# A change to a kernel

A Trainium2 kernel in raw Bass. Each change is traced through the code before it is run; then its result is given, and at the end why.

## The inputs

From the reference program:

~~~python
kernel_name = 'mk_gnn_ffn_d1_gnn_r32_d356f4'
~~~

The reference program's inputs, by name, type and shape:

~~~text
x: float32 [10000, 512]
src: int32 [10000]
dst: int32 [10000]
L0_gnn_W_self: float32 [3, 512, 512]
L0_gnn_W_neigh: float32 [3, 512, 512]
L0_gnn_b: float32 [3, 512]
L0_ffn_Wg: float32 [512, 8]
L0_ffn_W1: float32 [8, 512, 64]
L0_ffn_b1: float32 [8, 64]
L0_ffn_W2: float32 [8, 64, 512]
L0_ffn_b2: float32 [8, 512]
L0_ffn_ln_g: float32 [512]
L0_ffn_ln_b: float32 [512]
L0_ffn_out_g: float32 [512]
L0_ffn_out_b: float32 [512]
~~~

## The kernel

This version passes the check below. Parts that the changes do not touch are left out, as marked.

~~~python
from contextlib import ExitStack
import concourse.bass as bass
from concourse import mybir
ALU = mybir.AluOpType
ACT = mybir.ActivationFunctionType
AX = mybir.AxisListType
F32 = mybir.dt.float32
F16 = mybir.dt.float16
BF16 = mybir.dt.bfloat16
I32 = mybir.dt.int32
U32 = mybir.dt.uint32
P = 128
N = 10000
E = 10000
D = 512
KC = D // P
LAYERS = 3
EXPERTS = 8
HIDDEN = 64
EPT = P - 1
T = -(-E // EPT)
TN = -(-N // P)
NLAST = N - (TN - 1) * P
NP_, NF = 80, N // 80
# ... lines 25 to 27 left out
STEP_EDGES = 4
STEP_INFO = STEP_EDGES + 20
STEP_SLOTS = 28
STEP_SCATTER = 48
STEP_TABLES = 71
NODES_A_STEP = 7
# ... lines 34 to 39 stand in the diff
CARRY = 2.0 ** 14
WUP = 2.0 ** 12
LN_UP = 2.0 ** 10
H_UP = 2.0 ** 14
FF_UP = 2.0 ** 5
CONF_UP = 2.0 ** 6
# ... lines 46 to 51 left out
class Tile:
    def __init__(self, t, run=0):
        self.t, self.run = t, run
    def __add__(self, n):
        return Tile(self.t + n, self.run)
    @property
    def n(self):
        return self.t + self.run * T
    @property
    def own(self):
        return Tile(self.t)
    def slot(self, ring):
        return self.t % ring
    @property
    def group(self):
        return self.t // GROUP
    @property
    def place(self):
        return self.t % GROUP
    @property
    def ends_group(self):
        return self.place == GROUP - 1 or self.t == T - 1
    def landed(self, ring):
        before = self.run * ((T + ring - 1 - self.t % ring) // ring)
        return 16 * (self.t // ring + 1 + before)
def run_steps(tiles, stages, begin, end, run=0):
    for step in range(begin, end):
        for off, f in stages:
            if 0 <= step + off < tiles:
                f(Tile(step + off, run))
# ... lines 82 to 88 stand in the diff
    for a, b in zip(cuts, cuts[1:]):
# ... lines 90 to 96 stand in the diff
class NaturalSems:
    def __init__(self, sem):
        self.x = [sem(f"p0_x{i}") for i in range(X_RING)]
        self.ys = [sem(f"p0_ys{i}") for i in range(2)]
        self.s2 = [sem(f"p0_s2{i}") for i in range(2)]
        self.r = sem("p0_stats")
# ... lines 103 to 109 left out
        self.ht = sem("p0_ht")
        self.y = sem("p0_y")
        self.yhi = sem("p0_yhi")
        self.ylo = sem("p0_ylo")
        self.sp = sem("p0_own")
        self.sev = sem("p0_self")
class SlotSems:
    def __init__(self, sem):
# ... lines 118 to 122 left out
        self.s2 = [sem(f"s2{i}") for i in range(2)]
# ... lines 124 to 136 left out
        self.ht = sem("ht")
        self.y = sem("y")
        self.yhi = sem("yhi")
        self.ylo = sem("ylo")
        self.sp = sem("own")
        self.sev = sem("self")
class FfnSems:
    def __init__(self, sem):
        self.out = [sem(f"f3_out{i}") for i in range(2)]
        self.x2 = sem("f3_x2")
# ... lines 147 to 155 left out
        self.xlo = sem("f3_xlo")
# ... lines 157 to 172 left out
        self.hs = sem("f3_hs")
        self.fhi = sem("f3_fhi")
        self.flo = sem("f3_flo")
        self.down = sem("f3_down")
# ... lines 177 to 181 left out
        self.prior = [sem(f"f3_prior{i}") for i in range(2)]
        self.o = sem("f3_o")
def build(nc, x, src, dst, W_self, W_neigh, b, Wg, W1, b1, W2, b2, ln_g, ln_b, out_g, out_b, out):
    with ExitStack() as ctx:
# ... lines 186 to 191 left out
        def dram(name, shape, dt):
            return nc.dram_tensor(name, shape, dt)
        Yd = [dram(f"y_rows{l}", [N, 2 * D], F16) for l in range(LAYERS)]
# ... lines 195 to 198 left out
        NAMES = ["n0", "s0", "n1", "s1", "n2", "s2", "w1", "w2"]
        WT = {n: sb(f"w_{n}", [P, 2, KC, D], F16) for n in NAMES}
        wg16 = sb("wg16", [P, KC, 2 * EXPERTS], F16)
        b2s = sb("b2s", [P, D], F16)
        spread = sb("spread", [P, D], F16)
        iden_up = sb("iden_up", [P, P], F16)
        raw = sb("raw", [P, 2, KC, D])
        sq = sb("sq", [P, KC, D])
# ... lines 207 to 214 left out
        wgr = sb("wgr", [P, KC, EXPERTS])
        wgs = sb("wgs", [P, KC, EXPERTS])
        bgb = sb("bgb", [P, EXPERTS])
        b2r = sb("b2r", [6 * EXPERTS, D])
        b2h = sq[0:6 * EXPERTS, 3, 0:D // 2].bitcast(F16)
        sqb2 = sb("sqb2", [EXPERTS, D], BF16)
        sqw = sq[:, 0:2, :].rearrange("p c n -> p (c n)").bitcast(BF16).rearrange("p (c n) -> p c n", c=KC)
# ... lines 222 to 224 left out
        gcol = sb("gcol", [P, KC])
        bcol = sb("bcol", [P, KC])
        bmat = sb("bmat", [P, KC, P])
# ... lines 228 to 230 left out
        iden16 = sb("iden16", [P, P], F16)
# ... lines 232 to 235 left out
        iota16 = sb("iota16", [P, P], F16)
# ... lines 237 to 251 left out
        area = sb("area", [P, 12288])
        G = [sb(f"G{i}", [P, 2 * D], F16) for i in range(2)]
        G += [area[:, 22 * D + D * i:23 * D + D * i].bitcast(F16) for i in range(GRING - 2)]
        Sm = [sb(f"Sm{i}", [P, P], F16) for i in range(GRING)]
        Sl = [sb(f"Sl{i}", [P, D]) for i in range(2)]
        X = [sb(f"X{i}", [P, D]) for i in range(2)]
        R = [sb(f"R{i}", [P, D]) for i in range(2)]
        RR = [sb(f"RR{i}", [P, D]) for i in range(2)]
        junk = sb("junk", [P, D])
        HH = [sb(f"HH{i}", [P, 2, D], F16) for i in range(2)]
        HT = [sb(f"HT{i}", [P, 2, KC, P], F16) for i in range(2)]
        YB = [sb(f"YB{i}", [P, 2 * D], F16) for i in range(2)]
# ... lines 264 to 269 left out
        minus = sb("minus", [P, P], F16)
        c2row = sb("c2row", [P, P], F16)
        b1s = sb("b1s", [P, D], F16)
        b1h = sq[0:2, 3, 0:D // 2].bitcast(F16)
        psA = [ps(f"psA{i}", [P, D]) for i in range(2)]
        psT = [ps(f"psT{i}", [P, 2, KC, P], F16) for i in range(2)]
        psY = [ps(f"psY{i}", [P, D]) for i in range(2)]
        psS = [ps(f"psS{i}", [P, D]) for i in range(2)]
# ... lines 278 to 307 left out
        def view(at, parts, n, dt=F32):
            v = area[0:parts, at:at + n]
            return v if dt is F32 else v.bitcast(dt)
# ... lines 311 to 335 left out
        M_OF = {"n0": (W_neigh, 0), "s0": (W_self, 0), "n1": (W_neigh, 1), "s1": (W_self, 1),
                "n2": (W_neigh, 2), "s2": (W_self, 2)}
        C = {n: i for i, n in enumerate(NAMES)}
# ... lines 339 to 343 left out
        ph = [NaturalSems(sem), slot_sems, slot_sems, slot_sems]
        f3 = FfnSems(sem)
        XR = [area[:, 16 * D + D * i:16 * D + D * (i + 1)] for i in range(X_RING)]
        def ring(at, n):
            return [area[:, at + D * i:at + D * (i + 1)] for i in range(n)]
# ... lines 349 to 351 left out
        Z = ring(20 * D, 2)
        rawf = raw.rearrange("p a c n -> p (a c n)")
        OUT = [rawf[:, D * i:D * (i + 1)] for i in range(2)]
        FH = [rawf[:, D * (2 + i):D * (3 + i)].bitcast(F16).rearrange("p (a n) -> p a n", a=2) for i in range(2)]
        HS = [rawf[:, D * (4 + i):D * (5 + i)] for i in range(2)]
        HTR = []
# ... lines 358 to 363 stand in the diff
            at = late_at[0]
            late_at[0] = at + n
            v = late[0:parts, at:at + n]
            return v if dt is F32 else v.bitcast(dt)
        mvb = lt(4 * GROUP).rearrange("p (i t two) -> p i t two", i=2, two=2)
        vvb = lt(4 * GROUP).rearrange("p (i t two) -> p i t two", i=2, two=2)
# ... lines 370 to 380 left out
        phb = lt(GROUP, F16).rearrange("p (t k) -> p t k", k=2)
        plb = lt(2 * GROUP).rearrange("p (t k) -> p t k", k=2)
        W128 = lt(GROUP * P, F16).rearrange("p (i t n) -> p i t n", i=2, t=GROUP)
        WTT = [lt(P // 2, F16) for i in range(4)]
        zr = sb("zr", [P, 2])
        zv = sb("zv", [P, 2])
        zm = sb("zm", [P, 2, 2])
        st6b = sb("st6b", [P, 6])
        psX = psT[0]
        psWT = psT[1].rearrange("p a c n -> p (a c n)")
        psG = psA[1]
# ... lines 392 to 404 stand in the diff
            def load_weight(m):
                name = NAMES[m]
                if m >= 2:
                    sp.wait_ge(s_wlo, m - 1)
                    sp.wait_ge(s_whi, m - 1)
                to = raw[:, m % 2, :, :]
                if name == "w1":
                    for c in range(KC):
                        sp.dma_start(to[:, c, :].rearrange("p (e h) -> p e h", e=EXPERTS),
                                     W1[:, c * P:(c + 1) * P, :].rearrange("e p h -> p e h")).then_inc(s_wload[m % 2], 16)
                elif name == "w2":
                    w2f = W2.rearrange("e h d -> (e h) d")
                    for c in range(KC):
                        sp.dma_start(to[:, c, :], w2f[c * P:(c + 1) * P, :]).then_inc(s_wload[m % 2], 16)
                else:
                    w, l = M_OF[name]
                    for c in range(KC):
# ... lines 422 to 441 left out
            s = ph[0]
            def load_x(t):
                after(sp, s.rr, (t + (1 - X_RING)).n)
                rows = P if not (t.t == TN - 1) else NLAST
                i = t.slot(X_RING)
                sp.dma_start(XR[i][0:rows, :], x[bass.ds(t.t * P, rows), :]).then_inc(s.x[i], 16)
            def table_starts():
                sp.wait_ge(s_infoz, 2)
                sp.dma_start(info.rearrange("(p k) two -> p (k two)", p=NP_), zero).then_inc(s_tinit, 16)
                sp.dma_start(table.rearrange("(p k) two -> p k two", p=T), tinit).then_inc(s_tinit, 16)
            def store(t):
                rows = P if not (t.t == TN - 1) else NLAST
# ... lines 454 to 491 stand in the diff
            slot_limit = pool.alloc_register("slot_limit")
            pool.reg_mov(node_limit, N - 1)
            pool.reg_mov(slot_limit, SLOTS - 1)
            n = [0]
            def link(ins):
# ... lines 497 to 517 left out
            def columns(index, value, to, limit, rows, i, at, count):
                for k in range(at, at + count):
                    pool.indirect_dma_start(
                        to[:, :], bass.IndirectOffsetOnAxis(ap=index[0:rows, k:k + 1], axis=0),
                        value[0:rows, k, :], None, bounds_check=limit, oob_is_err=False).then_inc(s_sc[i], 16)
# ... lines 523 to 527 left out
            s = ph[0]
# ... lines 529 to 545 left out
            def slot_columns(t):
                g = t + -STEP_SCATTER
                i = t.slot(2)
                pool.wait_ge(s_sc[i], (g + -2).landed(2) * 4 + 640)
# ... lines 550 to 556 left out
            run_plan(TN, [(4, dev0)],
                     [(WSTEP(m) + 2, largest_norm, m) for m in range(N_FIRST, len(NAMES))]
                     + [(STEP_GATE + 2, largest_norm, CG), (STEP_EDGES, edge_columns_in, None), (STEP_INFO, info_done, None),
                        (STEP_SCATTER, slot_columns_in, None), (STEP_SCATTER + 20, slot_columns_done, None)],
                     [(STEP_EDGES, STEP_INFO, info_columns), (STEP_SCATTER, STEP_SCATTER + 20, slot_columns)])
            pool.wait_ge(s_tables, 1)
            for l in (1, 2, 3):
                s = ph[l]
                last = ph[l - 1]
# ... lines 566 to 573 stand in the diff
                    pool.indirect_dma_start(G[i][:, :], None, Yd[l - 1][:, :],
                                            bass.IndirectOffsetOnAxis(ap=srcT[:, t.t:t.t + 1], axis=0),
                                            bounds_check=node_limit, oob_is_err=False).then_inc(s.g[i], 16)
                def by_node(t, s=s, l=l):
# ... lines 578 to 583 stand in the diff
                    to, frm = (Sl[i], Sd0) if l == 1 else (X[i], x)
                    pool.indirect_dma_start(to[:, :], None, frm[:, :],
                                            bass.IndirectOffsetOnAxis(ap=pinT[:, t.t:t.t + 1], axis=0),
                                            bounds_check=node_limit, oob_is_err=False
                                            ).then_inc((s.x if l == 1 else s.xg)[i], 16)
                def norm(t, s=s, l=l):
# ... lines 590 to 593 left out
                def put_y(t, s=s, l=l):
                    i = t.slot(2)
                    pool.wait_ge(s.yhi, (t + 1).n)
                    pool.wait_ge(s.ylo, (t + 1).n)
                    pool.indirect_dma_start(Yd[l][:, :], bass.IndirectOffsetOnAxis(ap=poutT[:, t.t:t.t + 1], axis=0),
                                            YB[i][:, :], None, bounds_check=node_limit, oob_is_err=False
                                            ).then_inc(s.ys[i], 16)
# ... lines 601 to 607 stand in the diff
                t = t.own
                if not t.ends_group:
                    return
                g, k = t.group, t.place + 1
                i = g % 2
# ... lines 613 to 616 left out
            def norm3(t):
# ... lines 618 to 620 left out
                after(pool, f3.x2, (o + -1).n)
# ... lines 622 to 633 left out
            def put_out(t):
# ... lines 635 to 637 left out
                if t.t == 0:
                    for k in range(2):
                        pool.wait_ge(f3.prior[k], 16 * ((TN + 1 - k) // 2))
# ... lines 641 to 643 left out
            run_tiles(T, [(7, gather), (5, by_node), (4, norm3), (3, pow_of_group), (-9, zr_of),
# ... lines 645 to 648 left out
        def _(act):
# ... lines 650 to 662 left out
            def weight_hi(m):
                act.wait_ge(s_scale, m + 1)
                act.activation(WT[NAMES[m]][:, 0, :, :], raw[:, m % 2, :, :], ACT.Copy, scale=ups[:, m:m + 1]
                               ).then_inc(s_whi, 1)
            def gate_squares():
                act.wait_ge(s_wgain, 2)
                act.wait_ge(s_cn, 8)
                act.activation(sqw[:, 0, 0:KC * EXPERTS].rearrange("p (c e) -> p c e", c=KC), wgs[:, :, :], ACT.Square
# ... lines 671 to 673 left out
            s = ph[0]
            def hi0(t):
# ... lines 676 to 678 left out
                act.activation(HH[i][:, 0, :], R[i][:, :], ACT.Copy, scale=LN_UP).then_inc(s.hhi, 1)
            def yhi(t, l):
                i = t.slot(2)
                s = ph[l]
                act.wait_ge(s.y, (t + 1).n)
                if t.t >= 2:
                    act.wait_ge(s.ys[i], (t + -2).landed(2))
                k = Y_LN / (WUP * LN_UP) if l == 0 else Y_H / (WUP * H_UP)
                act.activation(YB[i][:, 0:D], psY[i][:, :], ACT.Copy, scale=k).then_inc(s.yhi, 1)
# ... lines 688 to 695 stand in the diff
                     + [(WSTEP(m), squares, m) for m in rest] + [(STEP_GATE, gate_squares, None)])
            def carry_hi(t, l):
                s = ph[l]
                i, nxt = t.slot(2), t + 1
                if t.t == T - 1:
                    return
                act.wait_ge(s.agg, (t + 1).n)
                o = nxt.slot(GRING)
                act.wait_ge(s.g[o], nxt.landed(GRING))
                act.activation(G[o][0:1, 0:D], psA[0 if l == 3 else i][0:1, :], ACT.Copy, scale=1.0 / CARRY
                               ).then_inc(s.chi, 1)
            def relu(t, l):
                s = ph[l]
# ... lines 709 to 712 left out
                else:
                    after(act, f3.x2, (t.own + -1).n)
                act.activation(RR[i][:, :], R[i][:, :], ACT.Relu).then_inc(s.rr, 1)
            def hhi(t, l):
                s = ph[l]
# ... lines 718 to 721 left out
                act.activation(HH[i][:, 0, :], RR[i][:, :], ACT.Copy, scale=scl[:, i:i + 1]).then_inc(s.hhi, 1)
            def first_carry(l):
                act.wait_ge(ph[l].g[0], Tile(0, l - 1).landed(GRING))
                act.activation(G[0][0:1, :], G[0][0:1, :], ACT.Copy, scale=0.0).then_inc(ph[l].c0, 1)
            for l in (1, 2):
                first_carry(l)
                run_tiles(T, [(2, lambda t, l=l: hhi(t, l)), (0, lambda t, l=l: yhi(t, l)),
                                      (3, lambda t, l=l: carry_hi(t, l)), (3, lambda t, l=l: relu(t, l))], l - 1)
            first_carry(3)
            def carry_rest_in(t):
# ... lines 732 to 735 left out
                act.activation(G[o][0:1, D:2 * D], psA[0][0:1, :], ACT.Copy, scale=1.0 / CARRY
                               ).then_inc(ph[3].clo, 1)
            def sum_squares3(t):
                i = t.slot(2)
                act.wait_ge(ph[3].rr, (t + 1).n)
                after(act, f3.ssf, (t.own + -1).n)
                act.activation(junk[:, :], RR[i][:, :], ACT.Square, accum_out=ss[:, i:i + 1]).then_inc(ph[3].dv2, 1)
            def xn(t):
# ... lines 744 to 746 left out
                after(act, f3.xlo, (t + -1).n)
                act.activation(XN[i], X2[t.slot(X2_RING)], ACT.Identity, bias=nbb[:, g, t.place:t.place + 1],
                               scale=pwb[:, g, t.place, 0:1]).then_inc(f3.xn, 1)
            def xhi(t):
# ... lines 751 to 754 left out
                act.activation(HH[i][:, 0, :], XN[i], ACT.Copy).then_inc(f3.xhi, 1)
            def txc(t):
                t = t.own
                act.wait_ge(f3.tx, (t + 1).n)
                after(act, f3.down, (t + (1 - FFN_RING)).n)
                act.activation(HTR[t.slot(FFN_RING)], psX[:, :, :, :], ACT.Copy).then_inc(f3.txc, 1)
# ... lines 761 to 768 left out
            def weights_in(t):
# ... lines 770 to 772 left out
                after(act, f3.down, (t + -3).n)
                act.activation(WTT[i][:, :], psWT[:, 0:P], ACT.Copy).then_inc(f3.wtt, 1)
            def gelu(t):
# ... lines 776 to 778 left out
                after(act, f3.hs, (t + -1).n)
                c = C["w1"]
                act.activation(GEL[i], psH[:, :], ACT.Gelu_apprx_tanh, scale=downs[:, c:c + 1]).then_inc(f3.gel, 1)
            def fhi(t):
                t = t.own
                i = t.slot(2)
                act.wait_ge(f3.hs, (t + 1).n)
                after(act, f3.down, (t + -1).n)
                act.activation(FH[i][:, 0, :], HS[i], ACT.Copy).then_inc(f3.fhi, 1)
            run_tiles(T, [(4, lambda t: carry_hi(t, 3)), (-2, txc), (-8, fhi), (4, lambda t: relu(t, 3)),
# ... lines 789 to 791 left out
        def _(dve):
# ... lines 793 to 865 left out
            def bias_columns():
                dve.wait_ge(s_bload, 16 * 15)
                for c in range(KC):
# ... lines 869 to 876 left out
            def weight_lo(m):
                dve.wait_ge(s_scale, m + 1)
                dve.wait_ge(s_whi, m + 1)
                parts = WT[NAMES[m]]
# ... lines 881 to 884 left out
            def gain():
# ... lines 886 to 891 left out
                for c in range(KC):
                    link(dve.tensor_scalar(w[:, c, :], w[:, c, :], gcol[:, c:c + 1], None, ALU.mult))
                dve.tensor_scalar(small[:, 0:1], ones[:, 0:1], 1.0, None, ALU.mult).then_inc(s_wgain, 1)
            def gate_gain():
                for c in range(KC):
# ... lines 897 to 914 left out
            def bias1_parts():
# ... lines 916 to 920 left out
                link(dve.tensor_scalar(sq[0:2, 0, :], b1b[0:2, :], ups[0:2, c1:c1 + 1], LN_UP / CARRY, ALU.mult, ALU.mult))
                link(dve.tensor_copy(b1h, sq[0:2, 0, :]))
                link(dve.tensor_tensor(sq[0:2, 1, :], sq[0:2, 0, :], b1h, ALU.subtract))
                link(dve.tensor_scalar(sq[0:2, 2, :], b1h, iden[0:2, 0:1], None, ALU.mult))
                link(dve.scalar_tensor_tensor(b1s[0:2, :], sq[0:2, 1, :], iden[0:2, 1:2], sq[0:2, 2, :], ALU.mult, ALU.add))
            def last_scales():
# ... lines 927 to 936 left out
                for name in ("s1", "s2"):
                    c = C[name]
                    link(dve.tensor_scalar(downs[:, c:c + 1], downs[:, c:c + 1], 1.0 / H_UP, None, ALU.mult))
            def bias2_parts():
                rows = 6 * EXPERTS
                at = slice(FINAL, FINAL + 1)
                row_no = iota_i[0:rows, 3 * P - 1:3 * P].bitcast(U32)
# ... lines 944 to 949 left out
                link(dve.tensor_scalar(spread[0:rows, :].rearrange("p (e h) -> p e h", e=EXPERTS),
                                       iota_row[0:rows, 0:EXPERTS].unsqueeze(2).to_broadcast([rows, EXPERTS, HIDDEN]),
                                       expert_no[:, 0:1], rowmask[:, 0:1], ALU.is_equal, ALU.mult))
                link(dve.tensor_scalar(b2h, b2r[:, :], ups[0:rows, at], None, ALU.mult))
                lo48 = sq[0:rows, 1, :]
                hi48 = sq[0:rows, 2, :]
                link(dve.scalar_tensor_tensor(lo48, b2r[:, :], ups[0:rows, at], b2h, ALU.mult, ALU.subtract))
                link(dve.tensor_scalar(hi48, b2h, rowmask[:, 0:1], None, ALU.mult))
                link(dve.tensor_scalar(small[0:rows, 4:5], rowmask[:, 0:1], -1.0, 1.0, ALU.mult, ALU.add))
                link(dve.scalar_tensor_tensor(b2s[0:rows, :], lo48, small[0:rows, 4:5], hi48, ALU.mult, ALU.add))
# ... lines 960 to 965 left out
            s = ph[0]
            def stats0(t):
                i = t.slot(X_RING)
                dve.wait_ge(s.x[i], t.landed(X_RING))
# ... lines 970 to 977 left out
            def norm0(t):
# ... lines 979 to 984 left out
            def lo0(t):
                i = t.slot(2)
                dve.wait_ge(s.hhi, (t + 1).n)
                dve.wait_ge(s.rr, (t + 1).n)
                dve.scalar_tensor_tensor(HH[i][:, 1, :], R[i][:, :], LN_UP, HH[i][:, 0, :], ALU.mult, ALU.subtract
                                         ).then_inc(s.hlo, 1)
            def turn(t, l):
# ... lines 992 to 999 stand in the diff
                dve.wait_ge(s.yhi, (t + 1).n)
                k = Y_LN / (WUP * LN_UP) if l == 0 else Y_H / (WUP * H_UP)
                dve.scalar_tensor_tensor(YB[i][:, D:2 * D], psY[i][:, :], k, YB[i][:, 0:D], ALU.mult, ALU.subtract
                                         ).then_inc(s.ylo, 1)
            def sev(t, l):
                s = ph[l]
                i = t.slot(2)
                dve.wait_ge(s.sp, (t + 1).n)
                if t.t >= 2:
                    dve.wait_ge(s.s2[i], (t + -2).landed(2))
# ... lines 1010 to 1015 stand in the diff
                link(dve.tensor_copy(iu[:, T:2 * T], upper[0:T, 0:T]))
                dve.wait_ge(s_nload, 16)
                link(dve.tensor_scalar(nZ, nI[:, :, 0], 0.0, None, ALU.is_equal))
                link(dve.tensor_tensor_scan(nCZ, ones[0:NP_, 0:NF], nZ, 0.0, ALU.mult, ALU.add))
                dve.tensor_copy(small[0:NP_, 5:6], nCZ[:, NF - 1:NF]).then_inc(s_tab, 1)
# ... lines 1021 to 1054 left out
                link(dve.reciprocal(invdeg[:, :], degf))
                for l in range(LAYERS):
                    c = C[f"n{l}"]
                    link(dve.tensor_scalar(invs[:, l, :], invdeg[:, :], downs[:, c:c + 1],
                                           WUP / (Y_LN if l == 0 else Y_H), ALU.mult, ALU.mult))
                dve.tensor_scalar(small[:, 0:1], ones[:, 0:1], 1.0, None, ALU.mult).then_inc(s_tables, 1)
# ... lines 1061 to 1067 stand in the diff
                     + [(WSTEP(m) + 5, weight_lo, m) for m in rest]
                     + [(WSTEP(C["w1"]) - 1, gain, None), (WSTEP(C["w1"]), gate_gain, None),
                        (STEP_GATE + 2, gate_norm, None),
                        (STEP_GATE + 3, gate_parts, None),
                        (STEP_GATE + 5, bias1_parts, None), (STEP_GATE + 7, last_scales, None),
                        (STEP_GATE + 9, bias2_parts, None),
# ... lines 1074 to 1078 left out
            def one_hot(t, l):
                s = ph[l]
                i = t.slot(GRING)
                after(dve, s.agg, (t + (1 - GRING)).n)
                dve.tensor_scalar(Sm[i][:, :], iota16[:, :], colT[:, t.t:t.t + 1], rowval[:, 0:1],
                                  ALU.is_equal, ALU.mult).then_inc(s.smat, 1)
            def carry_lo(t, l):
                s = ph[l]
# ... lines 1087 to 1089 left out
                dve.wait_ge(s.chi, (t + 1).n - t.run)
                dve.scalar_tensor_tensor(G[o][0:1, D:2 * D], psA[0 if l == 3 else i][0:1, :], 1.0 / CARRY,
                                         G[o][0:1, 0:D], ALU.mult, ALU.subtract).then_inc(s.clo, 1)
            def combine(t, l):
                s = ph[l]
                i = t.slot(2)
                if l == 1:
                    dve.wait_ge(s.x[i], t.landed(2))
                else:
                    dve.wait_ge(s.xs[i], Tile(t.t, l - 2).landed(2))
                dve.wait_ge(s.agg, (t + 1).n)
                if l == 3 and not (t.t == T - 1):
                    dve.wait_ge(s.chi, (t + 1).n - t.run)
# ... lines 1103 to 1105 left out
            def sum_squares(t, l):
                s = ph[l]
# ... lines 1108 to 1111 left out
            def sum_floor(t, l):
                s = ph[l]
                i = t.slot(2)
                dve.wait_ge(s.dv2, (t + 1).n)
                after(dve, s.sc, (t + -1).n)
                up = 1.0 if l == 3 else H_UP ** -2
                dve.tensor_scalar(ssm[:, i:i + 1], ss[:, i:i + 1], 1e-24, up, ALU.max, ALU.mult).then_inc(s.ss, 1)
            def hlo(t, l):
                s = ph[l]
                i = t.slot(2)
                dve.wait_ge(s.hhi, (t + 1).n)
# ... lines 1123 to 1132 stand in the diff
                i, q = t.slot(2), t.slot(X2_RING)
                dve.wait_ge(s.sc, (t + 1).n)
                dve.wait_ge(s.rr, (t + 1).n)
                t = t.own
                dve.wait_ge(s.xg[i], t.landed(2))
                after(dve, f3.o, (t + (1 - X2_RING)).n)
                dve.scalar_tensor_tensor(X2[q], RR[i][:, :], scl[:, i:i + 1], X[i][:, :], ALU.mult, ALU.add
                                         ).then_inc(f3.x2, 1)
            def x2_stats(t):
                t = t.own
                dve.wait_ge(f3.x2, (t + 1).n)
# ... lines 1144 to 1159 left out
            def group_scales(t):
# ... lines 1161 to 1174 left out
            def xlo(t):
# ... lines 1176 to 1178 left out
                dve.tensor_tensor(HH[i][:, 1, :], XN[i], HH[i][:, 0, :], ALU.subtract).then_inc(f3.xlo, 1)
# ... lines 1180 to 1203 left out
            def hots(t):
# ... lines 1205 to 1214 left out
            def confidences(t):
# ... lines 1216 to 1233 left out
            def hs(t):
# ... lines 1235 to 1238 left out
                dve.scalar_tensor_tensor(HS[i], GEL[i], downs[:, CB:CB + 1], psW[:, :], ALU.mult, ALU.mult
                                         ).then_inc(f3.hs, 1)
# ... lines 1241 to 1245 left out
            def z_stats(t):
                t = t.own
                dve.wait_ge(f3.down, (t + 1).n)
                dve.bn_stats(st6b[:, :], psO[t.slot(2)][:, :]).then_inc(f3.bnz, 1)
            def z_mean_var(t):
# ... lines 1251 to 1254 left out
            def z_gain(t):
# ... lines 1256 to 1260 left out
            def result(t):
                t = t.own
                i = t.slot(2)
                dve.wait_ge(f3.o1, (t + 1).n)
                dve.wait_ge(f3.zr, (t + 1).n)
                if t.t >= 2:
# ... lines 1267 to 1276 stand in the diff
            pe.wait_ge(s_constv, 1)
            def tp(o, i, rows):
                return pe.transpose(o, i, iden[0:rows, 0:rows])
            def bias_products():
                m = C["w1"]
                pe.wait_ge(s_bm, 1)
                pe.wait_ge(s_wload[m % 2], 64 * (m // 2 + 1))
                for c in range(KC):
                    mm = pe.matmul(psA[1][:, :], bmat[:, c, :], raw[:, m % 2, c, :], start=(c == 0), stop=(c == KC - 1))
                mm.then_inc(s_ffb, 1)
                pe.wait_ge(s_cmax, m)
                for c in range(KC):
                    mm = pe.matmul(psA[0][:, 0:EXPERTS], bmat[:, c, :], wgr[:, c, :], start=(c == 0), stop=(c == KC - 1))
                mm.then_inc(s_ffb, 1)
            def square_sums(m):
# ... lines 1292 to 1294 left out
                for c in range(KC):
                    mm = pe.matmul(psA[0][:, :], ones16[:, :], sqw[:, c, :], start=(c == 0),
                                   stop=(c == KC - 1 and name != "w2"))
                if name == "w2":
                    pe.wait_ge(s_sqb, 1)
                    mm = pe.matmul(psA[0][:, :], ones16[0:EXPERTS, :], sqb2[:, :], start=False, stop=True)
                mm.then_inc(s_cn, 1)
            def gate_sums():
                pe.wait_ge(s_sq, 9)
                pe.wait_ge(s_cmax, 8)
                for c in range(KC):
                    mm = pe.matmul(psA[0][:, 0:EXPERTS], ones16[:, :], sqw[:, 0, EXPERTS * c:EXPERTS * (c + 1)], start=(c == 0),
                                   stop=(c == KC - 1))
                mm.then_inc(s_cn, 1)
# ... lines 1309 to 1313 left out
            def turn_nodes():
                pe.wait_ge(s_tab, 5)
                for k, a in enumerate((nSL, node_no[:, :], nDG)):
                    mm = tp(psA[1][0:NF, k * NP_:(k + 1) * NP_], a, NP_)
                mm.then_inc(s_tabp, 1)
# ... lines 1319 to 1322 left out
            def turn_edges():
                pe.wait_ge(s_tab, 3)
                for k, a in enumerate((eCOL, eSLOT, eDEG, eDST, eSRC)):
                    mm = tp(psA[1][:, k * T:(k + 1) * T], a, T)
                mm.then_inc(s_tabp, 1)
# ... lines 1328 to 1333 left out
            def turn(t, l):
                s = ph[l]
                i = t.slot(2)
                pe.wait_ge(s.hhi, (t + 1).n)
                pe.wait_ge(s.hlo, (t + 1).n)
                after(pe, s.ht, (t + -1).n)
                for a in range(2):
                    for c in range(KC):
                        mm = pe.transpose(psT[i][:, a, c, :], HH[i][:, a, c * P:(c + 1) * P], iden16[:, :])
                mm.then_inc(s.tr, 1)
            def neigh(t, l):
                s = ph[l]
                i = t.slot(2)
                pe.wait_ge(s.ht, (t + 1).n)
# ... lines 1348 to 1361 stand in the diff
                        (STEP_SLOTS - 1, counts_before, None), (STEP_SCATTER - 2, turn_nodes, None),
                        (STEP_TABLES + 1, turn_slots, None)])
            pe.wait_ge(s_wlo, len(NAMES))
            pe.wait_ge(s_tables, 1)
            def aggregate(t, l):
                s = ph[l]
                i = t.slot(2)
                g = t.slot(GRING)
                pe.wait_ge(s.g[g], t.landed(GRING))
                pe.wait_ge(s.smat, (t + 1).n)
                if t.t == 0:
                    pe.wait_ge(s.c0, t.run + 1)
                else:
                    pe.wait_ge(s.clo, t.n - t.run)
                back = 0 if l == 3 else -1
                after(pe, s.r, (t + back).n)
                acc = psA[0 if l == 3 else i][:, :]
# ... lines 1379 to 1386 stand in the diff
                pe.wait_ge(f3.xhi, (t + 1).n)
                pe.wait_ge(f3.xlo, (t + 1).n)
                after(pe, f3.txc, t.t)
                for a in range(2):
                    for c in range(KC):
                        mm = pe.transpose(psX[:, a, c, :], HH[i][:, a, c * P:(c + 1) * P], iden16[:, :])
                mm.then_inc(f3.tx, 1)
            def gate(t):
# ... lines 1395 to 1397 left out
                products(pe, psG[:, 0:EXPERTS], HTR[t.slot(FFN_RING)], wg16.rearrange("p c (a e) -> p a c e", a=2)
                         ).then_inc(f3.gate, 1)
            def turn_w(t):
# ... lines 1401 to 1405 left out
            def up(t):
                t = t.own
                h = HTR[t.slot(FFN_RING)]
                w = WT["w1"]
                after(pe, f3.gel, t.t)
                for m in range(KC):
                    cols = slice(m * P, (m + 1) * P)
                    first = True
                    for c in range(KC):
                        for a, bpart in ((0, 0), (1, 0), (0, 1)):
                            pe.matmul(psH[:, cols], w[:, bpart, c, cols], h[:, a, c, :], start=first, stop=False)
                            first = False
                    mm = pe.matmul(psH[:, cols], b1s[:, cols], c2row[:, :], start=False, stop=True)
                mm.then_inc(f3.up, 1)
            def spread_w(t):
                t = t.own
                pe.wait_ge(f3.wtt, (t + 1).n)
                after(pe, f3.hs, t.t)
                for m in range(KC):
                    mm = pe.matmul(psW[:, m * P:(m + 1) * P], spread[:, m * P:(m + 1) * P], WTT[t.slot(4)][:, :],
                                   start=True, stop=True)
                mm.then_inc(f3.spread, 1)
            def down(t):
# ... lines 1429 to 1434 left out
                products(pe, psO[i][:, :], FH[i].rearrange("p a (c n) -> p a c n", c=KC), WT["w2"], stop=False)
                for a in range(2):
                    for c in range(KC):
                        pe.matmul(psO[i][:, c * P:(c + 1) * P], h[:, a, c, :], iden_up[:, :], start=False, stop=False)
                pe.matmul(psO[i][:, :], WTT[t.slot(4)][:, :], b2s[:, :], start=False, stop=True).then_inc(f3.down, 1)
            def carry_rest(t):
                if t.t == T - 1:
                    return
                o = (t + 1).slot(GRING)
                pe.wait_ge(s.r, (t + 1).n)
# ... lines 1445 to 1452 stand in the diff
_OUTS = [((N, D), 'float32')]
def kernel(**inputs):
    import numpy as _np
    import concourse.bacc as _bacc
    from concourse import mybir as _mybir
# ... lines 1458 to 1460 left out
    for name in _INS:
        a = _np.ascontiguousarray(inputs[name])
        arrays[f"in_{name}_dram"] = a
        args.append(nc.dram_tensor(f"in_{name}_dram", a.shape, _mybir.dt.from_np(a.dtype), kind="ExternalInput").ap())
    for i, (shape, dtype) in enumerate(_OUTS):
        dt = _mybir.dt.from_np(_np.dtype(dtype))
        args.append(nc.dram_tensor(f"out_{i}_dram", shape, dt, kind="ExternalOutput").ap())
# ... lines 1468 to 1470 left out
~~~

## The check

Each version is built for the chip and then run in the instruction-level simulator with its race detector on. The run must end, and the outputs must be finite and agree with the reference within bounds. A version can fail by a data race, a semaphore race, a deadlock, NaN or inf, wrong values, a read of memory that it has not written, or a refusal by the build. The simulator fills memory that was never written with NaN and refuses most reads of bytes that still belong to an earlier tile.

## Change 1, to the kernel above

~~~diff
--- before.py
+++ after.py
@@ -34,6 +34,8 @@
 X_RING = 4
 def WSTEP(m):
     return 2 + 4 * (m - N_FIRST) + (m == 6)
+LATE = (3, 5, 10)
+LATE_AHEAD = 3
 GRING = 4
 BIG = float(1 << 20)
 LN_EPS = 1e-5
@@ -82,7 +84,7 @@
 def run_tiles(tiles, stages, run=0):
     offs = [o for o, _ in stages]
     run_steps(tiles, stages, -max(max(offs), 0), tiles - min(min(offs), 0), run)
-def run_plan(tiles, stages, jobs, windows=()):
+def run_plan(tiles, stages, jobs, windows=(), run=0):
     offs = [o for o, _ in stages]
     begin, end = -max(max(offs), 0), tiles - min(min(offs), 0)
     cuts = sorted({begin, end} | {j[0] for j in jobs} | {e for w in windows for e in w[:2]})
@@ -90,7 +92,12 @@
         for at, f, arg in jobs:
             if at == a:
                 f() if arg is None else f(arg)
-        run_steps(tiles, stages + [(0, f) for x, y, f in windows if x <= a and b <= y], a, b)
+        run_steps(tiles, stages + [(0, f) for x, y, f in windows if x <= a and b <= y], a, b, run)
+def late_place(t, l):
+    k = t.t - (T - LATE[l])
+    return k if k >= 0 else None
+def late_tile(k, l):
+    return Tile(T - LATE[l] + k, max(l - 1, 0))
 def after(eng, sem, n):
     if n > 0:
         eng.wait_ge(sem, n)
@@ -358,6 +365,18 @@
         for name in ("n0", "s0"):
             flat = WT[name].rearrange("p a c n -> p (a c n)")
             HTR += [flat[:, 2 * D * i:2 * D * (i + 1)].rearrange("p (a c n) -> p a c n", a=2, c=KC) for i in range(4)]
+        def as_turned(words):
+            return words.bitcast(F16).rearrange("p (a c n) -> p a c n", a=2, c=KC)
+        HT_LATE = [as_turned(area[:, 8 * D + D * i:8 * D + D * (i + 1)]) for i in range(max(LATE[0], LATE[1]))]
+        spare = WT["s1"].rearrange("p a c n -> p (a c n)").bitcast(F32)
+        HT_LAST = [as_turned(spare[:, D * i:D * (i + 1)]) for i in range(4)]
+        HT_LAST += [as_turned(sq[:, i, :]) for i in range(4)]
+        HT_LAST += [as_turned(rawf[:, D * i:D * (i + 1)]) for i in (6, 7)]
+        def turned_rows(t, l):
+            k = late_place(t, l)
+            if k is None:
+                return HT[t.slot(2)][:, :, :, :]
+            return HT_LAST[k] if l == 2 else HT_LATE[k]
         late = WT["n1"].rearrange("p a c n -> p (a c n)").bitcast(F32)
         late_at = [0]
         def lt(n, dt=F32, parts=P):
@@ -392,13 +411,11 @@
         psH = psY[0]
         psW = psY[1]
         psO = psS
-        def products(eng, acc, lhs, w, stop=True):
-            n = 0
-            for c in range(KC):
-                for a, bpart in ((0, 0), (0, 1), (1, 0)):
-                    mm = eng.matmul(acc, lhs[:, a, c, :], w[:, bpart, c, :], start=(n == 0),
-                                    stop=(stop and n == 3 * KC - 1))
-                    n += 1
+        def products(eng, acc, lhs, w, stop=True, chunks=range(KC)):
+            for c in chunks:
+                for n, (a, bpart) in enumerate(((0, 0), (0, 1), (1, 0))):
+                    mm = eng.matmul(acc, lhs[:, a, c, :], w[:, bpart, c, :], start=(c == 0 and n == 0),
+                                    stop=(stop and c == KC - 1 and n == 2))
             return mm
         @block.sync
         def _(sp):
@@ -454,38 +471,48 @@
                 sp.wait_ge(s.yhi, (t + 1).n)
                 sp.wait_ge(s.ylo, (t + 1).n)
                 sp.dma_start(Yd[0][bass.ds(t.t * P, rows), :], YB[t.slot(2)][0:rows, :]).then_inc(s.ys[t.slot(2)], 16)
+                if late_place(t, 0) is None:
+                    store_own(t)
+            def store_own(t):
+                rows = P if not (t.t == TN - 1) else NLAST
                 sp.wait_ge(s.sev, (t + 1).n)
                 sp.dma_start(Sd0[bass.ds(t.t * P, rows), :], SB[t.slot(2)][0:rows, :]).then_inc(s.s2[t.slot(2)], 16)
             run_plan(TN, [(5, load_x), (-1, store)],
                      [(-2, small_loads, None), (-2, table_starts, None), (-1, load_weight, 2), (0, load_weight, 3)]
                      + [(WSTEP(m - 1) + 1, load_weight, m) for m in range(4, len(NAMES))])
+            for k in range(LATE[0]):
+                store_own(late_tile(k, 0))
             for l in (1, 2):
                 s = ph[l]
-                q = ph[l - 1]
-                if l == 2:
-                    for i in range(2):
-                        sp.wait_ge(q.s2[i], 16 * ((T + 1 - i) // 2))
                 def load_self(t, s=s, l=l):
                     after(sp, s.r, (t + -1).n)
+                    sp.wait_ge(s.s2[t.slot(2)], Tile(t.t, l - 2).landed(2))
                     sp.dma_start(Sl[t.slot(2)][:, :], Sd[l - 1][bass.ds(t.t * P, P), :]).then_inc(s.xs[t.slot(2)], 16)
                 def store_self(t, s=s, l=l):
                     sp.wait_ge(s.sev, (t + 1).n)
                     sp.dma_start(Sd[l][bass.ds(t.t * P, P), :], SB[t.slot(2)][:, :]).then_inc(s.s2[t.slot(2)], 16)
+                def store_early(t, l=l, store_self=store_self):
+                    if late_place(t, l) is None:
+                        store_self(t)
                 if l == 1:
-                    run_tiles(T, [(0, store_self)])
+                    run_tiles(T, [(0, store_early)])
+                    store_late = store_self
                 else:
                     def out_bias(t):
                         t = t.own
                         rows = P if not (t.t == TN - 1) else NLAST
                         sp.dma_start(out[bass.ds(t.t * P, rows), :], obb[0:rows, :]).then_inc(f3.prior[t.slot(2)], 16)
-                    run_tiles(T, [(0, store_self), (5, load_self), (2, out_bias)], 1)
+                    run_plan(T, [(0, store_early), (5, load_self), (2, out_bias)],
+                             [(-3, store_late, late_tile(k, 1)) for k in range(LATE[1] - 1)]
+                             + [(0, store_late, late_tile(LATE[1] - 1, 1))], run=1)
             s = ph[3]
-            for i in range(2):
-                sp.wait_ge(ph[2].s2[i], 2 * 16 * ((T + 1 - i) // 2))
+            store_last = store_self
             def load_self3(t):
                 after(sp, s.r, (t + -1).n)
+                sp.wait_ge(s.s2[t.slot(2)], Tile(t.t, 1).landed(2))
                 sp.dma_start(Sl[t.slot(2)][:, :], Sd[2][bass.ds(t.t * P, P), :]).then_inc(s.xs[t.slot(2)], 16)
-            run_tiles(T, [(6, load_self3)], 2)
+            run_plan(T, [(6, load_self3)],
+                     [(max(k - LATE_AHEAD, -1) - 3, store_last, late_tile(k, 2)) for k in range(LATE[2])], run=2)
         @block.gpsimd
         def _(pool):
             node_limit = pool.alloc_register("node_limit")
@@ -566,8 +593,6 @@
                 tiles = TN if l == 1 else T
                 for i in range(2):
                     pool.wait_ge(last.ys[i], (2 if l == 3 else 1) * 16 * ((tiles + 1 - i) // 2))
-                    if l == 1:
-                        pool.wait_ge(last.s2[i], 16 * ((tiles + 1 - i) // 2))
                 def gather(t, s=s, l=l):
                     i = t.slot(GRING)
                     after(pool, s.agg, (t + (1 - GRING)).n)
@@ -578,6 +603,9 @@
                     i = t.slot(2)
                     own = t.own
                     if l == 1:
+                        if t.t == 0:
+                            for k in range(2):
+                                pool.wait_ge(ph[0].s2[k], 16 * ((TN + 1 - k) // 2))
                         after(pool, s.r, (t + -1).n)
                     else:
                         after(pool, f3.x2, (own + -1).n)
@@ -601,7 +629,12 @@
                 if l < 3:
                     st = [(6, gather), (0, put_y), (3, norm)]
                     if l == 1:
-                        st.append((5, by_node))
+                        def by_node_late(t, by_node=by_node):
+                            if t.t == 1:
+                                by_node(Tile(0))
+                            if t.t >= 1:
+                                by_node(t)
+                        st.append((5, by_node_late))
                     run_tiles(T, st, l - 1)
             s = ph[3]
             def pow_of_group(t):
@@ -688,8 +721,9 @@
             def turn0(t):
                 i = t.slot(2)
                 act.wait_ge(s.tr, (t + 1).n)
-                after(act, s.sp, (t + -1).n)
-                act.activation(HT[i][:, :, :, :], psT[i][:, :, :, :], ACT.Copy).then_inc(s.ht, 1)
+                if late_place(t, 0) is None:
+                    after(act, s.sp, (t + -1).n)
+                act.activation(turned_rows(t, 0), psT[i][:, :, :, :], ACT.Copy).then_inc(s.ht, 1)
             rest = range(N_FIRST, len(NAMES))
             run_plan(TN, [(2, hi0), (0, lambda t: yhi(t, 0)), (1, turn0)],
                      [(-1, weight_hi, 0), (0, weight_hi, 1)] + [(WSTEP(m) + 4, weight_hi, m) for m in rest]
@@ -992,8 +1026,9 @@
                 s = ph[l]
                 i = t.slot(2)
                 dve.wait_ge(s.tr, (t + 1).n)
-                after(dve, s.sp, (t + -1).n)
-                dve.tensor_copy(HT[i][:, :, :, :], psT[i][:, :, :, :]).then_inc(s.ht, 1)
+                if late_place(t, l) is None:
+                    after(dve, s.sp, (t + -1).n)
+                dve.tensor_copy(turned_rows(t, l), psT[i][:, :, :, :]).then_inc(s.ht, 1)
             def ylo(t, l):
                 s = ph[l]
                 i = t.slot(2)
@@ -1010,6 +1045,9 @@
                 c = C[f"s{l}"]
                 dve.scalar_tensor_tensor(SB[i][:, :], psS[i][:, :], downs[:, c:c + 1], bias[:, l, :],
                                          ALU.mult, ALU.add).then_inc(s.sev, 1)
+            def sev_early(t, l):
+                if late_place(t, l) is None:
+                    sev(t, l)
             def unplaced_nodes():
                 link(dve.tensor_scalar(smat, ones[0:T, 0:NP_], stot, None, ALU.mult))
                 link(dve.tensor_copy(iu[:, 0:T], iden[0:T, 0:T]))
@@ -1061,7 +1099,7 @@
             FREE_STEPS = -(-NF // NODES_A_STEP)
             rest = range(N_FIRST, len(NAMES))
             run_plan(TN,
-                     [(-1, lambda t: sev(t, 0)), (2, norm0), (4, stats0), (2, lo0), (0, lambda t: ylo(t, 0))],
+                     [(-1, lambda t: sev_early(t, 0)), (2, norm0), (4, stats0), (2, lo0), (0, lambda t: ylo(t, 0))],
                      [(-3, weight_norm, 1), (-2, weight_scale, 1), (-1, weight_lo, 0), (0, weight_lo, 1),
                       (0, self_down, None), (1, bias_columns, None), (1, edges, None), (3, edges_turned, None)]
                      + [(WSTEP(m) + 2, weight_norm, m) for m in rest] + [(WSTEP(m) + 3, weight_scale, m) for m in rest]
@@ -1123,10 +1161,14 @@
                 dve.scalar_tensor_tensor(HH[i][:, 1, :], RR[i][:, :], scl[:, i:i + 1], HH[i][:, 0, :],
                                          ALU.mult, ALU.subtract).then_inc(s.hlo, 1)
             for l in (1, 2):
-                run_tiles(T, [(5, lambda t, l=l: one_hot(t, l)), (1, lambda t, l=l: turn(t, l)),
+                def sev_late(k, l=l):
+                    sev(late_tile(k, l - 1), l - 1)
+                late_steps = [(-3 if l == 1 or k < LATE[1] - 1 else 0, sev_late, k) for k in range(LATE[l - 1])]
+                run_plan(T, [(5, lambda t, l=l: one_hot(t, l)), (1, lambda t, l=l: turn(t, l)),
                                       (2, lambda t, l=l: hlo(t, l)), (0, lambda t, l=l: ylo(t, l)), (3, lambda t, l=l: carry_lo(t, l)),
                                       (3, lambda t, l=l: combine(t, l)), (3, lambda t, l=l: sum_squares(t, l)),
-                                      (3, lambda t, l=l: sum_floor(t, l)), (0, lambda t, l=l: sev(t, l))], l - 1)
+                                      (3, lambda t, l=l: sum_floor(t, l)), (0, lambda t, l=l: sev_early(t, l))],
+                         late_steps, run=l - 1)
             s = ph[3]
             dve.memset(W128[:, :, :, 6 * EXPERTS:P], 0.0).then_inc(f3.pad, 1)
             def x2(t):
@@ -1267,10 +1309,13 @@
                     dve.wait_ge(f3.out[i], (t + -2).landed(2))
                 dve.scalar_tensor_tensor(OUT[i], Z[i], zr[:, i:i + 1], X2[t.slot(X2_RING)], ALU.mult, ALU.add
                                          ).then_inc(f3.o, 1)
-            run_tiles(T, [(-8, hs), (3, x2), (2, group_scales), (-4, confidences), (3, x2_stats),
+            def sev_last(k):
+                sev(late_tile(k, 2), 2)
+            run_plan(T, [(-8, hs), (3, x2), (2, group_scales), (-4, confidences), (3, x2_stats),
                           (4, lambda t: combine(t, 3)), (-3, logits), (-8, flo), (-3, largest), (3, x2_mean_var),
                           (-3, largest_index), (6, lambda t: one_hot(t, 3)), (-3, gaps), (3, group_vars),
-                          (-9, z_stats), (-3, hots), (-9, z_mean_var), (-10, result), (-9, z_gain), (-1, xlo)], 2)
+                          (-9, z_stats), (-3, hots), (-9, z_mean_var), (-10, result), (-9, z_gain), (-1, xlo)],
+                     [(max(k - LATE_AHEAD, -1) - 3, sev_last, k) for k in range(LATE[2])], run=2)
         @block.tensor
         def _(pe):
             pe.wait_ge(s_const, 1)
@@ -1348,14 +1393,22 @@
                 after(pe, s.ylo, (t + -1).n)
                 if l == 0 and t.t == 0:
                     pe.wait_ge(s_wlo, 1)
-                products(pe, psY[i][:, :], HT[i], WT[f"n{l}"]).then_inc(s.y, 1)
-            def own(t, l):
-                s = ph[l]
-                i = t.slot(2)
-                after(pe, s.sev, (t + -1).n)
+                products(pe, psY[i][:, :], turned_rows(t, l), WT[f"n{l}"]).then_inc(s.y, 1)
+            def own_begins(t, l):
+                after(pe, ph[l].sev, (t + -1).n)
                 if l == 0 and t.t == 0:
                     pe.wait_ge(s_wlo, 2)
-                products(pe, psS[i][:, :], HT[i], WT[f"s{l}"]).then_inc(s.sp, 1)
+                products(pe, psS[t.slot(2)][:, :], turned_rows(t, l), WT[f"s{l}"], chunks=range(KC // 2))
+            def own_ends(t, l):
+                products(pe, psS[t.slot(2)][:, :], turned_rows(t, l), WT[f"s{l}"], chunks=range(KC // 2, KC)
+                         ).then_inc(ph[l].sp, 1)
+            def own(t, l):
+                if late_place(t, l) is None:
+                    own_begins(t, l)
+                    own_ends(t, l)
+            def own_late(k, l):
+                own_begins(late_tile(k, l), l)
+                own_ends(late_tile(k, l), l)
             run_plan(TN, [(0, lambda t: neigh(t, 0)), (1, lambda t: turn(t, 0)), (0, lambda t: own(t, 0))],
                      [(WSTEP(m) + 1, square_sums, m) for m in range(N_FIRST, len(NAMES))]
                      + [(2, turn_edges, None), (WSTEP(C["w1"]) - 2, bias_products, None), (STEP_GATE + 1, gate_sums, None),
@@ -1379,8 +1432,10 @@
                 pe.matmul(acc, Sm[g][:, :], G[g][:, 0:D], start=True, stop=False)
                 pe.matmul(acc, Sm[g][:, :], G[g][:, D:2 * D], start=False, stop=True).then_inc(s.agg, 1)
             for l in (1, 2):
-                run_tiles(T, [(0, lambda t, l=l: neigh(t, l)), (1, lambda t, l=l: turn(t, l)),
-                                     (0, lambda t, l=l: own(t, l)), (3, lambda t, l=l: aggregate(t, l))], l - 1)
+                late_steps = [(-3 if l == 1 or k < LATE[1] - 1 else -1, lambda k, l=l: own_late(k, l - 1), k)
+                              for k in range(LATE[l - 1])]
+                run_plan(T, [(0, lambda t, l=l: neigh(t, l)), (1, lambda t, l=l: turn(t, l)),
+                             (0, lambda t, l=l: own(t, l)), (3, lambda t, l=l: aggregate(t, l))], late_steps, run=l - 1)
             def turn_x(t):
                 t = t.own
                 i = t.slot(2)
@@ -1445,8 +1500,18 @@
                 pe.wait_ge(s.chi, (t + 1).n - t.run)
                 pe.matmul(psA[0][:, :], minus[:, :], G[o][:, 0:D], start=False, stop=True,
                           skip_group_check=True).then_inc(f3.rest, 1)
+            def own_last_begins(t):
+                k = t.t + LATE_AHEAD
+                if k < LATE[2]:
+                    own_begins(late_tile(k, 2), 2)
+            def own_last_ends(t):
+                k = t.t + LATE_AHEAD
+                if k < LATE[2]:
+                    own_ends(late_tile(k, 2), 2)
             s = ph[3]
-            run_tiles(T, [(4, lambda t: aggregate(t, 3)), (-2, turn_x), (-9, down), (4, carry_rest), (-7, turn_w),
+            for k in range(LATE_AHEAD):
+                own_late(k, 2)
+            run_tiles(T, [(4, lambda t: aggregate(t, 3)), (4, own_last_begins), (-2, turn_x), (-9, down), (4, carry_rest), (4, own_last_ends), (-7, turn_w),
                           (-7, up), (-7, spread_w), (-2, gate)], 2)
 _INS = ['x', 'src', 'dst', 'L0_gnn_W_self', 'L0_gnn_W_neigh', 'L0_gnn_b', 'L0_ffn_Wg', 'L0_ffn_W1', 'L0_ffn_b1',
         'L0_ffn_W2', 'L0_ffn_b2', 'L0_ffn_ln_g', 'L0_ffn_ln_b', 'L0_ffn_out_g', 'L0_ffn_out_b']
~~~

### Trace

1. The hunks in order.
 - `LATE = (3, 5, 10)`, `LATE_AHEAD = 3`, `run` in `run_plan`, `late_place`, `late_tile`: late tiles are 76..78 (l=0), 74..78 (l=1), 69..78 (l=2), as T = TN = 79.
 - `HT_LATE` in area 8D..13D; `HT_LAST` over WT["s1"], sq, rawf slots 6 and 7; `products` gets `chunks`.
 - SP: `store_own`, `store_early`, `store_late`, `store_last`; the bulk `s2` waits before phases 2 and 3 become a per-tile wait in the loads.
 - Pool: the `ph[0].s2` wait moves into `by_node`; `by_node_late`.
 - ACT and DVE: turns write `turned_rows`; late ones drop the `sp` wait. DVE: `sev_early`, `sev_late`, `sev_last`.
 - PE: `own` is split, `own_late` at the next phase's start, `own_last_begins/ends` in phase 3.

2. Are the numbers in `products` unchanged? With all chunks, start falls at c=0, n=0 and stop at c=3, n=2, as before. Split into chunks 0,1 and 2,3, start comes once and stop once. Between the halves in phase 3 come `turn_x`, `down`, `carry_rest` in program order. The halves lie at steps -4..2 (k=3..9, tile 0..6, offset 4); `down`, the only other psS writer there, begins at step 9. psA and psX are other tiles of a whole 2 KiB each. The Trainium skill's PSUM page says `first_mm` clears bits only in its own bank, so the open sum survives.

3. Do the new buffers fit? WT["s1"] holds 2·4·512 fp16 = 2048 words = 4 slots of D; sq gives 4; rawf is 8D, with OUT, FH, HS in 0..5, so none of these uses 6 and 7. Ten slots for LATE[2] = 10. s1 is last read by `own_late(4, 1)` in early phase 2, and DVE's `sev` waits for that `sp` long before `turn(69, 2)` writes. What the left-out setup views place at area 8D..13D is not visible, so no claim rests there.

4. Phase 0 to phase 1, by hand. PE at step -3: own 76 needs sev>=75, own 77 sev>=76, own 78 sev>=77. DVE runs one_hot 0 and 1, then at -3 sev 76, 77, 78. sev 78 needs s2[0] landed for tile 76, which SP's `store_own` loop supplies. Pool at step -4 runs `by_node_late(1)`, which calls `by_node(0)` and waits for 40·16 and 39·16 on `ph[0].s2`. Nothing in that chain waits for Pool, so it does not hang.

5. Are psS and SB safe when phase 1 reuses them? Tile 78 and the next tile 0 are both slot 0, since 79 is odd. `own(0,1)` follows `neigh(0,1)`, which waits for `ht`, incremented by DVE's turn at step -1, after sev 78 at step -3. psS[0] is therefore ordered. `sev(0,1)` writes SB[0] after `combine(0,1)`, whose `s.x[0]` came from `by_node(0)` after all `ph[0].s2`. Both are closed here.

6. Phase 1 to phase 2. The lists differ: on DVE `(-3 if l == 1 or k < LATE[1] - 1 else 0, sev_late, k)`, so k=4 (tile 78) is at step 0; on PE the same k is at step -1. Deadlock question first: `turn(0,2)` waits sp >= (-1)+79 = 78, met by own 77 at PE step -3. sev 76 and 77 need stores 74 and 75, issued by SP at -3 after load_self 0 and 1, whose r waits of 78 and 79 were met in phase 1. sev 78 needs sp>=79, from PE step -1. No cycle appears.

7. Is psS[0] safe now? PE step -1: `own_late(4, 1)` writes tile 78 into psS[0]. PE step 0: `neigh(0,2)`, `turn(1,2)`, `own(0,2)`. That last runs `after(pe, ph[l].sev, (t + -1).n)` with t = Tile(0,1), so n = 78. Counting sev: tile 77 makes it 78, tile 78 makes it 79. The wait passes without sev 78 having run, though `psS[t.slot(2)]` is psS[0] again.

8. Does another wait close it, as `ht` did in step 5? `neigh(0,2)` waits ht>=80, from DVE `turn(0,2)` at step -1, before sev 78 at DVE step 0. Its ylo wait is 78, from layer 1. PE `turn(1,2)` waits hhi>=81 and hlo>=81; `hlo(1)` is at DVE step -1 too (offset 2), and ACT's `hhi(1)` is needed by that same `hlo(1)`, which waits for it. After `hlo(1)` DVE still has carry_lo(2), combine(2), sum_squares(2), sum_floor(2), and only then `sev_late(4)`. So PE may start tile 0's matmuls in psS[0] while `scalar_tensor_tensor(SB[i], psS[i], ...)` for tile 78 has not read it. Nothing orders the write against the read. PE has eight transposes left before that write, against four DVE operations, so the overlap is plausible in time also. The Trainium skill's PSUM page says the hardware does not arbitrate TensorE and VectorE in one bank and quadrant, and that semaphores must keep them apart.

9. SB in the same place. `sev` guards only `if t.t >= 2`. `sev(0,2)` at DVE step 0 writes SB[0] with no `s2` wait, while SP's `store_late` of tile 78 reads SB[0], issued after sev 78. The removed bulk wait `16 * ((T + 1 - i) // 2)` used to stand before every phase 2 load, and `combine` waited on those loads. The new `Tile(t.t, l - 2).landed(2)` asks only 16·(t//2+1), so loads 0..3 do not imply store 78. This is a second unordered pair; SB[1] with store 77 has the same gap at `sev(1,2)`.

10. Phase 3 briefly. `sev_last` for k=9 is at DVE step 3; psO's first write, at PE step 9, comes with FH data made after DVE `hs` at step 8. Loads wait `Tile(t.t, 1).landed(2)`, matching store counts of run 1. No fault is visible there.

11. Weighing. No cycle or illegal operand is seen in the printed lines. First met is psS[0] at the start of phase 2: PE's tile 0 write against DVE's read of tile 78, unordered on every schedule, with SB[0] and SB[1] close behind. Wrong values could follow, but the race detector should report the race first. The forecast is a data race.

Verdict before the run: it fails with a data race (chance of passing: 5 in 100).

### Result

The version failed with a data race.

~~~text
RaceCondition: Single-core race (core 0)
WRITE(Sl0) without proper synchronization with prior op WRITE(Sl0) that updates x0 to 640, but this WRITE only waited on x0 >= 624. Both are SDMA packets (numbered per (queue, engine) ring, over the whole run, in the order their producers registered them): prior is packets on SWDGE queue 0 (qPoolDynamic) engines 0,1,2,3,4,5,6,7,8,9,10,11,12,13,14,15 (#393 on engine 0); current is packets on HWDGE queue of SP (qSPDynamicHW) engines 0,1,2,3,4,5,6,7,8,9,10,11,12,13,14,15 (#366 on engine 0): different DMA queues, and nothing but a waited semaphore orders packets across queues. Remedy: wait the ear [cut]
Prior Instruction I-2798 :  PL DMACopy wait:S[r]>=77 out=[dt.float32@Sl0_set:[[512, 128], [1, 512]]] in=[dt.float32@self_rows0_set:[[512, 10000], [1, 512]], dt.uint32@pinT_set+78:[[79, 128], [1, 1]], R[Pool_node_limit]] queue=qPoolDynamic mode=Copy oob_is_err=False cce_op=AluOpType.bypass single_packet=False ant_dge_precooked=False  update:S[x0]+=16
Current Instruction I-820 :  SP DMACopy wait:S[s20]>=16 out=[dt.float32@Sl0_set:[[512, 128], [1, 512]]] in=[dt.float32@self_rows1_set:[[512, 128], [1, 512]]] queue=qSPDynamicHW mode=Copy oob_is_err=True cce_op=AluOpType.bypass single_packet=False ant_dge_precooked=True  update:S[xs0]+=16
~~~

## Trying a fix

Prior is Pool's `by_node(78)`, which takes `x0` to 640; it waited on `r` >= 77. Current is `load_self` of tile 0 in phase 2, with `s20` >= 16; the quoted 624 is the proven part of `x0`. The remedy is cut. The load asks `r` for `(t + -1).n` = -1 + 79 = 78, so combine 77 is done but not combine 78, which reads `Sl[0]`: T is odd, so tiles 78 and 0 share slot 0. The removed bulk `s2` wait covered this. A repair can ask for 79, and 158 in `load_self3`. Waiting on the reader also covers the earlier writer. The same slip stands in `own_begins` (`sev` 78, needing 79 for `psS[0]`) and in `sev`, whose `t.t >= 2` skips stores 78 and 77 of `SB`.

~~~diff
--- before.py
+++ after.py
@@ -486,5 +486,5 @@
                 s = ph[l]
                 def load_self(t, s=s, l=l):
-                    after(sp, s.r, (t + -1).n)
+                    after(sp, s.r, t.n if t.t == 0 else (t + -1).n)
                     sp.wait_ge(s.s2[t.slot(2)], Tile(t.t, l - 2).landed(2))
                     sp.dma_start(Sl[t.slot(2)][:, :], Sd[l - 1][bass.ds(t.t * P, P), :]).then_inc(s.xs[t.slot(2)], 16)
@@ -509,5 +509,5 @@
             store_last = store_self
             def load_self3(t):
-                after(sp, s.r, (t + -1).n)
+                after(sp, s.r, t.n if t.t == 0 else (t + -1).n)
                 sp.wait_ge(s.s2[t.slot(2)], Tile(t.t, 1).landed(2))
                 sp.dma_start(Sl[t.slot(2)][:, :], Sd[2][bass.ds(t.t * P, P), :]).then_inc(s.xs[t.slot(2)], 16)
@@ -1041,6 +1041,5 @@
                 i = t.slot(2)
                 dve.wait_ge(s.sp, (t + 1).n)
-                if t.t >= 2:
-                    dve.wait_ge(s.s2[i], (t + -2).landed(2))
+                after(dve, s.s2[i], (t + -2).landed(2))
                 c = C[f"s{l}"]
                 dve.scalar_tensor_tensor(SB[i][:, :], psS[i][:, :], downs[:, c:c + 1], bias[:, l, :],
@@ -1396,5 +1395,5 @@
                 products(pe, psY[i][:, :], turned_rows(t, l), WT[f"n{l}"]).then_inc(s.y, 1)
             def own_begins(t, l):
-                after(pe, ph[l].sev, (t + -1).n)
+                after(pe, ph[l].sev, t.n if t.t == 0 else (t + -1).n)
                 if l == 0 and t.t == 0:
                     pe.wait_ge(s_wlo, 2)
~~~

Tile 0's loads now follow the last combine of the run before. In phase 2 `own` of tile 0 waits for `sev` 79, and `sev` of tiles 0 and 1 for `s2` at 640 and 624. The new risk is a deadlock: `sev` 78 at DVE step 0 needs only `sp` from PE step -1 and store 76, and store 78 is issued at SP step 0 before DVE needs it, so no cycle appears. Left-out buffers that alias the late areas remain a risk. Chance of passing: 82 in 100.

The patched version passed the check.

The run confirms that the patched version builds, ends without a reported race or deadlock and agrees with the reference; it was not run on a chip. The waits cure the fault. They give up overlaps that touch one slot: tile 0's load beside `combine` of tile 78, `own` of tile 0 beside `sev` of tile 78, and `sev` of tile 0 beside store 78. The try also counts store 77 as a slip in `sev`, and there it is wrong. Load 3 follows store 77 on SP's queue, both spread 128 partitions over the same 16 rings, and within one ring a later packet's write comes after an earlier packet's read. `combine` of tile 3 waits for load 3 before `sev` of tile 1 writes `SB[1]`. Only store 78, issued after load 4, was left open. That `combine` increments `r` and reads `Sl[0]` was taken from left-out lines. No run tested the `load_self3`, `own_begins` or `sev` hunk alone, so none is proven needed.

## Why change 1 failed

A load that refills a ring slot must be ordered after the last reader of that slot, and a pass of 79 tiles over two slots begins in the slot where the previous pass ended. Before the change, the bulk wait stood behind tile 78's store, hence behind its `sev` and its `combine`.

A chip could compute wrong values. The Trainium skill's DMA page says that a waited completion semaphore is what orders two DMAs, and the load waits for neither tile 78's gather nor its `combine`, so tile 78 could be combined with layer 2's rows (not run).

The trace in hindsight. The forecast of a data race was right, but the pair named as first met was not the one reported: step 11's "First met is psS[0]" should be `Sl[0]`, loaded at SP step -5. Step 6 computed the r waits of "78 and 79" correctly but used them only for the deadlock question.

Step 10's "No fault is visible there" is false: `load_self3(0)` waits for r >= 157, while tile 78 of run 1 likely makes it 158, again in slot 0.

Steps 7 and 8, which decided the verdict, hold against the code, and so does step 9 for `SB[0]`. The message shows neither of these pairs, and no run tested either alone; the patched version orders both. Step 9's "SB[1] with store 77 has the same gap" is false, and so is step 11 where it repeats it, because the waited load 3 already orders that pair. Step 3 left the area views open; the failing run does not settle them, but the patched version keeps them unchanged and passes the check.

To carry over. When a bulk wait between two passes over the same ring is replaced by per-tile waits, recompute each "previous tile" count at tile 0 of the next pass. With an odd tile count and two slots, the last tile shares slot 0, so every buffer of that ring (`Sl`, `psS`, `SB`) needs the last tile's own count, unless another wait already orders that tile's last use, as `ht` did for `psS[0]` in step 5.
